# A change to a kernel

A Trainium2 kernel in raw Bass. Each change is traced through the code before it is run; then its result is given, and at the end why.

## The inputs

From the reference program:

~~~python
kernel_name = 'mk_rec_standalone_d1_rec_r8_b88c2e'
~~~

The reference program's inputs, by name, type and shape:

~~~text
r_user: int32 [2048, 1]
r_item: int32 [2048, 3]
r_rec_his: int32 [2048, 200, 3]
L0_rec_table_user: float32 [6250, 64]
L0_rec_table_i1: float32 [1000, 32]
L0_rec_table_i2: float32 [1000, 32]
L0_rec_table_i3: float32 [1000, 32]
L0_rec_w_att1: float32 [36, 384]
L0_rec_b_att1: float32 [36]
L0_rec_w_att2: float32 [1, 36]
L0_rec_b_att2: float32 [1]
L0_rec_w1: float32 [200, 256]
L0_rec_b1: float32 [200]
L0_rec_a1: float32 [200]
L0_rec_g1: float32 [200]
L0_rec_be1: float32 [200]
L0_rec_w2: float32 [80, 200]
L0_rec_b2: float32 [80]
L0_rec_a2: float32 [80]
L0_rec_g2: float32 [80]
L0_rec_be2: float32 [80]
L0_rec_w3: float32 [1, 80]
L0_rec_b3: float32 [1]
~~~

## The kernel

This version passes the check below. Parts that the changes do not touch are left out, as marked.

~~~python
from contextlib import ExitStack
import concourse.bass as bass
# ... lines 3 to 8 stand in the diff
ACT = mybir.ActivationFunctionType
AX = mybir.AxisListType
FEAT = (1, 2, 0)
def build(nc, r_user, r_item, r_his, table_user, table_i1, table_i2, table_i3, w_att1, b_att1,
          w_att2, b_att2, w1, b1, a1, g1, be1, w2, b2, a2, g2, be2, w3, b3, out):
    B, HIST, NF = r_his.shape
    V, D = table_i1.shape
    VU, DU = table_user.shape
    HID = w_att1.shape[0]
    H1, H2 = w1.shape[0], w2.shape[0]
    tables = (table_i1, table_i2, table_i3)
    E = NF * D
# ... lines 21 to 27 stand in the diff
    HB = 8
    LP = LO + 1
    HJ, U, W = HB + NF * HI, NF * LP, NF * LO
    TILE, HALF = 128, 64
    TILES = B // TILE
# ... lines 33 to 39 stand in the diff
    assert HI * LO == V and HJ <= 128 and STEPS * 8 == TILE and 2 * POS == HIST
    with ExitStack() as ctx:
        def sb(name, shape, dt=F32):
            return ctx.enter_context(nc.sbuf_tensor(name, shape, dt))
        def pb(name, shape, dt=F32):
            return ctx.enter_context(nc.psum_tensor(name, shape, dt))
        def sem(name):
            return ctx.enter_context(nc.semaphore(name))
        scoretab_flat = sb("scoretab", [128, 2 * NF * HALF * 3 * LO], BF16)
        scoretab = scoretab_flat[:, :].rearrange("p (h j b k v) -> p h j b k v", h=2, j=NF, b=HALF, k=3)
        scores_flat = sb("scores_b", [HJ, TILE * 3 * LO], BF16)
# ... lines 51 to 77 stand in the diff
        minus_identb = sb("minus_identb", [128, 128], BF16)
        table_blk = sb("table_blk", [HJ, LO, NF, D])
        tableT = sb("tableT", [E + 1, LO, HJ])
# ... lines 81 to 96 left out
        userT = sb("userT", [DU, TILE])
# ... lines 98 to 107 left out
        par2 = sb("par2", [H2, 4])
# ... lines 109 to 114 stand in the diff
        probs = table_blk[0:1, :, :, :].rearrange("p l j e -> p (l j e)")[:, 0:B]
# ... lines 116 to 122 left out
        sel = pb("sel", [128, 4, 512])
# ... lines 124 to 129 stand in the diff
        item_ids_in = sem("item_ids_in")
# ... lines 131 to 135 left out
        const_ready = sem("const_ready")
# ... lines 137 to 139 left out
        mapq_ready = sem("mapq_ready")
# ... lines 141 to 156 stand in the diff
        score_ready = sem("score_ready")
# ... lines 158 to 160 left out
        wsum_full = sem("wsum_full")
# ... lines 162 to 164 left out
        scoretab_in = [sem(f"scoretab_in{c}") for c in range(5)]
# ... lines 166 to 168 left out
        task_full = sem("task_full")
        task_copied = sem("task_copied")
        dve_tail = sem("dve_tail")
        dve_tail_pre = sem("dve_tail_pre")
# ... lines 173 to 180 left out
        item_kept = sem("item_kept")
# ... lines 182 to 212 stand in the diff
            return IN_LAST if isinstance(t, int) and t == TILES - 1 else EVERY
        def tasks_start(t):
            if isinstance(t, int) and t == 0:
                return len(prologue)
# ... lines 217 to 222 stand in the diff
        split_at = {}
# ... lines 224 to 228 left out
        AHEAD = 2
# ... lines 230 to 236 left out
        def _(sp):
            def await_ge(signal, value):
                sp.wait_ge(signal, value)
                if not isinstance(value, int):
                    sp.sem_inc(sp_passed, 1)
# ... lines 242 to 248 left out
            sp.dma_start(w2col[0:HID, E:E + 1], w_att2.rearrange("o h -> h o")).then_inc(weights_in, 16)
            sp.dma_start(wd[0:HID, E:E + 1], b_att1.rearrange("(h o) -> h o", o=1)).then_inc(weights_in, 16)
            sp.dma_start(wd[HID:HID + 1, E:E + 1], b_att2.rearrange("(h o) -> h o", o=1)).then_inc(weights_in, 16)
            sp.wait_ge(blk_zero, 1)
            for j in range(NF):
# ... lines 254 to 276 stand in the diff
                if isinstance(t, int) and t == 0:
                    sp.wait_ge(scoretab_zero, b0 // HALF + 1)
                else:
                    await_ge(sel_full, SLOTS * t - (SLOTS - b1 // 4))
                hb, rows = b0 // HALF, slice(b0 % HALF, b0 % HALF + b1 - b0)
                for j in range(NF):
                    r = slice(hi_first(j), hi_first(j) + HI)
                    sp.dma_start(scoretab[r, hb, j, rows, :, :].rearrange("p b k v -> p (b k v)"),
                                 scores_b[r, b0:b1, :, :].rearrange("p b k v -> p (b k v)")
                                 ).then_inc(scoretab_in[c], 16)
            def keep_x1(t):
                await_ge(task_copied, task_before(t + 1, FIN_SLOT + PARTS) + 1)
                sp.dma_start(x1_rows[:, :, bass.ds(t * TILE, TILE)], x1_tile[:, :, :]).then_inc(x1_out, 16)
            def tile(t, last=False):
# ... lines 291 to 302 stand in the diff
                        keep_x1(t - 1)
                    if n == 11 and last:
                        sp.wait_ge(x1_out, 16 * (TILES - 2))
                        sp.wait_ge(scoretab_in[CHUNKS - 1], TILES * NF * 16)
# ... lines 307 to 315 stand in the diff
            with sp.Fori(1, TILES - 1) as t:
                tile(t)
            tile(TILES - 1, last=True)
            sp.wait_ge(head_copied, 8)
            sp.dma_start(out.rearrange("(o b) -> o b", o=1), probs).then_inc(out_done, 16)
            sp.wait_ge(out_done, 16)
        @block.gpsimd
        def _(pool):
            n_step = [0]
            def await_ge(signal, value):
                pool.wait_ge(signal, value)
                if not isinstance(value, int):
                    pool.sem_inc(pool_passed, 1)
            def chain(ins):
                n_step[0] += 1
                ins.then_inc(pool_step, 1)
                pool.wait_ge(pool_step, n_step[0])
# ... lines 333 to 370 left out
            def step(t, n, last=False):
                split(t, n)
                if n == 1 and not last:
                    await_ge(task_full, task_before(t, 0) + 1)
                    copy_item_ids(t + 2, 2 * t + 3)
                    gather_items((0,))
                if n == 2 and not last:
# ... lines 378 to 392 stand in the diff
            chain(pool.tensor_scalar(column, iota_lo[0:1, 0:LO], float(LO - MID), None, ALU.add))
# ... lines 394 to 399 stand in the diff
            for c in range(NF + 1):
                rows = V if c < NF else VU
                src = item_ids[:, :, FEAT[c]] if c < NF else user_ids[:, :]
# ... lines 403 to 421 left out
        def _(pe):
            def await_ge(signal, value):
# ... lines 424 to 451 stand in the diff
                for b in range(4):
# ... lines 453 to 459 stand in the diff
            def split_piece(r, piece, copied, first=False):
                o = split_bank(first, r)
                l0, l1 = ROUNDS[r]
                if piece in (1, 2):
                    await_ge(split_copied, copied)
# ... lines 465 to 475 left out
            def task(what, seq, t, part=0, parts_n=1):
# ... lines 477 to 506 left out
                elif name == "w1uT":
                    for m in range(2):
                        mm = pe.transpose(misc[0:DU, m * MH:(m + 1) * MH], w1_rows[:, m, 2 * E:2 * E + DU],
                                          identf[0:MH, 0:MH])
                elif name == "w2T":
                    for m in range(2):
# ... lines 513 to 523 stand in the diff
                                      identf[:, :])
                elif name == "query":
                    if isinstance(t, int) and t == 0:
                        await_ge(mapq_ready, 1)
                    mm = pe.matmul(misc[0:E + 1, 0:TILE], mapq[:, :], item_now[:, :], start=True, stop=True)
# ... lines 529 to 538 left out
                elif name == "layer1":
# ... lines 540 to 542 left out
                    for m in range(2):
# ... lines 544 to 546 left out
                        mm = pe.matmul(o, w1T[0:DU, 2, m, :], userT[:, :], start=False, stop=True)
# ... lines 548 to 554 stand in the diff
                    if end in here:
                        task("finish", task_before(t, end), t - 1, s - FIN_SLOT, PARTS)
# ... lines 557 to 567 stand in the diff
                    add_scores(t - 1, s - LAG + SLOTS)
                if s in split_at and not last:
                    r, piece = split_at[s]
# ... lines 571 to 577 stand in the diff
                for r in range(NR):
                    if stage == 0 and r == 0:
                        await_ge(task_copied, QUERY0)
# ... lines 581 to 588 stand in the diff
            with pe.Fori(0, (TILES - 2) // RUN) as run:
# ... lines 590 to 610 left out
        def _(act):
# ... lines 612 to 644 left out
            def task(what, seq, t):
# ... lines 646 to 657 left out
                elif name == "w1T":
                    ins = act.activation(w1T[:, 0:2, :, :].rearrange("p g m h -> p (g m h)"), misc[0:E, 0:4 * MH], ACT.Copy)
                elif name == "w1uT":
                    ins = act.activation(w1T[0:DU, 2, :, :].rearrange("p m h -> p (m h)"), misc[0:DU, 0:2 * MH], ACT.Copy)
# ... lines 662 to 675 stand in the diff
                    if not (isinstance(t, int) and t <= 1):
# ... lines 677 to 708 left out
            def scale_raw(h):
# ... lines 710 to 750 stand in the diff
                    if first <= s < first + NF:
# ... lines 752 to 757 stand in the diff
                    r, piece = split_at[s]
                    stage = piece if piece in (1, 2) else 0
                    if r == 0 and stage == 0:
# ... lines 761 to 780 stand in the diff
                for s in range(SLOTS):
# ... lines 782 to 812 left out
            for q in range(4):
                act.wait_ge(head_full, 4 + q + 1)
                act.activation(probs[:, q * 512:(q + 1) * 512], sel[0:1, q, :], ACT.Sigmoid,
# ... lines 816 to 836 stand in the diff
                if n == 0:
                    dve.wait_ge(task_copied, DIGITS0 if isinstance(t, int) and t == 0 else tasks_start(t))
                elif n == 8:
                    dve.wait_ge(task_copied, task_before(t, 3) + 1)
# ... lines 841 to 847 stand in the diff
                                  ALU.is_equal).then_inc(lo_ready, 1)
            def pick(t, s):
                k = t * SLOTS + s
# ... lines 851 to 858 stand in the diff
                dve.wait_ge(lo_ready, k + 1)
                dve.wait_ge(parts_ready, k + 1)
                if not (isinstance(k, int) and k < 2):
                    dve.wait_ge(wsum_full, 2 * k - 2)
                ins = dve.tensor_tensor(
# ... lines 864 to 868 left out
                ins.then_inc(scaled_ready, 1)
            def make_digits(h, op, taken):
                if op == 0:
                    dve.wait_ge(raw_f_ready, h + 1)
# ... lines 873 to 894 stand in the diff
                    make_digits(2 * t + 2, n - 5, task_before(t, 3) + 1)
                if 12 <= n <= 14 and not last:
                    make_digits(2 * t + 3, n - 12, task_before(t, 21) + 1)
                if n > 0:
# ... lines 899 to 911 stand in the diff
            dve.memset(tableT[E:E + 1, :, :], 0.0).then_inc(dve_tail_pre, 1)
            dve.memset(item_now[E:E + 1, :], 1.0)
            dve.wait_ge(dve_tail_pre, 3)
            dve.memset(tableT[E:E + 1, :, hi_first(NF - 1):HJ], 1.0).then_inc(blk_zero, 1)
            dve.wait_ge(weights_in, (NF + 3) * 16)
            flat = [wa[:, a, :, :].rearrange("p j e -> p (j e)") for a in range(4)]
            dve.tensor_tensor(wd[0:HID, 0:E], flat[1], flat[2], ALU.subtract).then_inc(attw_ready, 1)
# ... lines 919 to 945 stand in the diff
                step(0, n)
            with dve.Fori(1, TILES - 1) as t:
# ... lines 948 to 951 left out
            scale(TILES - 1, STEPS - 1)
            dve.wait_ge(x1_in, 16)
# ... lines 954 to 960 stand in the diff
                dve.wait_ge(dve_tail_pre, tail_n[0])
            def moments(x, rows, m0, m1, q0):
                for m in range(m0, m1):
                    for q in range(q0, 4):
                        ins = dve.bn_stats(stats[0:rows, m, q, :], x(m)[:, q * 512:(q + 1) * 512])
# ... lines 966 to 1012 left out
    rows = inputs["r_user"].shape[0]
# ... lines 1014 to 1017 left out
~~~

## The check

Each version is built for the chip and then run in the instruction-level simulator with its race detector on. The run must end, and the outputs must be finite and agree with the reference within bounds. A version can fail by a data race, a semaphore race, a deadlock, NaN or inf, wrong values, a read of memory that it has not written, or a refusal by the build. The simulator fills memory that was never written with NaN and refuses most reads of bytes that still belong to an earlier tile. The race detector takes semaphore waits and drains, with what follows from them, as order. Queue order serves between TensorE's matmuls and transposes, except in the row-tile case below; on another engine it does not order a compute instruction's write after an earlier compute instruction's read, whatever the distance. It also counts as data races, when nothing orders them, two engines on one PSUM bank and 32-partition quadrant, reads included; two matmuls from different row tiles of one tiling mode into one bank and quadrant; and two Pool instructions in which different Q7 cores both read or both write the same 16 partitions, the cores being counted from each operand's start partition. A wait on an engine's compute instruction covers its earlier compute instructions. Most reads of SBUF or PSUM bytes last written under another tensor's name are refused, padding included.

## Change 1, to the kernel above

~~~diff
--- before.py
+++ after.py
@@ -3,6 +3,7 @@
 from concourse import mybir
 F32 = mybir.dt.float32
 BF16 = mybir.dt.bfloat16
+FP16 = mybir.dt.float16
 I32 = mybir.dt.int32
 U32 = mybir.dt.uint32
 ALU = mybir.AluOpType
@@ -21,7 +22,7 @@
     EPS = 1e-8
     ROUND = 1.5 * 2.0 ** 23
     POS = HIST // 2
-    POSP = 112
+    BLK = 128
     HI, LO = 40, 25
     MID = LO // 2
     FAR = 2.0 ** 100
@@ -33,7 +34,12 @@
     STEPS = 16
     SLOTS = 32
     PER = 16
-    RING = 6
+    RING = 4
+    PIECES = 4
+    RUN4 = 16 // PIECES
+    KINDS = 4
+    ROWS_H = KINDS * NF
+    ONES = 0x3C003C00
     MH = H1 // 2
     ROUNDS = ((0, 4), (4, 8), (8, 12), (12, 16), (16, 19), (19, 22), (22, 25))
     NR = len(ROUNDS)
@@ -51,27 +57,30 @@
         scores_b = scores_flat[:, :].rearrange("p (b k v) -> p b k v", k=3, v=LO)
         wsum_ring = sb("wsum_ring", [128, 2, W, TILE // 4])
         weightsum = sb("weightsum", [128, 4, LO, TILE // 4])
-        onehot_hi = sb("onehot_hi", [POSP, RING, PER, HJ], BF16)
+        onehot_hi = sb("onehot_hi", [BLK, RING, PER, HJ], BF16)
         onehot_lo = sb("onehot_lo", [POS, 2, PER, NF, LP], BF16)
         scaled_lo = sb("scaled_lo", [POS, 2, PER, 3, U], BF16)
-        hiT = sb("hiT", [128, 4, PER * POSP + 128 - POSP], BF16)
+        hiT = sb("hiT", [HJ, RING, PER, BLK], BF16)
+        digit_rows = sb("digit_rows", [128, 2 * PER * POS], FP16)
+        distance = sb("distance", [128, 4, HJ], FP16)
+        distance_row = onehot_hi[0:1, :, :, :].rearrange("p r g m -> p (r g) m")[:, 0:ROWS_H + 1, :].bitcast(FP16)
+        high_row = sb("high_row", [1, 2, HI])
+        low_digits = sb("low_digits", [2 * HALF, KINDS, NF, POS], FP16)
+        identh = sb("identh", [128, 128], FP16)
         score_j = sb("score_j", [POS, 2, PER, NF])
         score_2 = sb("score_2", [POS, PER])
         score = sb("score", [POS, PER])
         score_r = sb("score_r", [POS, PER])
         parts = sb("parts", [POS, 2, PER, 3, 2], BF16)
-        digits = sb("digits", [POS, 2, 2, 2 * HALF, NF, 2], BF16)
-        far_rows = sb("far_rows", [1, 3, LO], BF16)
+        digits = sb("digits", [POS, 2, 2 * HALF, NF, 2], BF16)
+        far_rows = sb("far_rows", [1, 4, LO], BF16)
         far = sb("far", [HB, NF, LO], BF16)
         raw = sb("raw", [2 * HALF, POS * NF], I32)
         raw_f = sb("raw_f", [2 * HALF, POS * NF])
         digit_hi = sb("digit_hi", [2 * HALF, POS * NF], BF16)
-        centre = sb("centre", [POS, 1])
         offset = sb("offset", [2 * HALF, 1])
         far_column = sb("far_column", [1, LO])
-        digits_b = sb("digits_b", [2 * HALF, 2, POS * NF], BF16)
         iota_i = sb("iota_i", [POS, HI], I32)
-        iota_hi = sb("iota_hi", [POS, HI], BF16)
         iota_lo = sb("iota_lo", [POS, LP], BF16)
         identf = sb("identf", [128, 128])
         identb = sb("identb", [128, 128], BF16)
@@ -109,6 +118,7 @@
         b3s = sb("b3s", [1, 1])
         x1_tile = sb("x1_tile", [MH, 2, TILE])
         x1_rows = nc.dram_tensor("x1_rows", [MH, 2, B], F32).ap()
+        digit_store = nc.dram_tensor("digit_store", [2 * TILES, ROWS_H, 2 * HALF, POS], FP16).ap()
         stats = raw_f[:, 0:72].rearrange("p (m q s) -> p m q s", m=3, q=4)
         mv = raw_f[:, 72:78].rearrange("p (m s) -> p m s", m=3)
         dice = raw_f[:, 80:104].rearrange("p (m s) -> p m s", m=3)
@@ -124,6 +134,9 @@
         wsum_ps = pb("wsum_ps", [128, 2, 512])
         acc = pb("acc", [128, 512])
         misc = pb("misc", [128, 512])
+        sel_flat = sel[:, :, :].rearrange("p q c -> p (q c)")
+        dist = sel[:, 3, 0:RUN4 * POS]
+        SEL_AT = (512 - 6 * W, 1024 - 2 * W)
         weights_in = sem("weights_in")
         tables_in = sem("tables_in")
         small_in = sem("small_in")
@@ -141,16 +154,24 @@
         ids_ready = sem("ids_ready")
         raw_f_ready = sem("raw_f_ready")
         digit_hi_ready = sem("digit_hi_ready")
-        digits_b_ready = sem("digits_b_ready")
+        digits_ready = sem("digits_ready")
+        squares_ready = sem("squares_ready")
+        rows_out = sem("rows_out")
+        rows_in = [sem(f"rows_in{q}") for q in range(4)]
+        distance_row_zero = sem("distance_row_zero")
+        distance_row_made = sem("distance_row_made")
+        distance_zero = sem("distance_zero")
+        distance_in = sem("distance_in")
+        digit_rows_set = sem("digit_rows_set")
+        dist_full = sem("dist_full")
+        dist_copied = sem("dist_copied")
+        hi_in = [sem(f"hi_in{i}") for i in range(RING)]
+        pads_zero = sem("pads_zero")
         bias_ready = sem("bias_ready")
-        hi_ready = sem("hi_ready")
         lo_ready = sem("lo_ready")
-        hiT_in = [sem(f"hiT_in{i}") for i in range(4)]
-        rim_zero = sem("rim_zero")
         x1_out = sem("x1_out")
         x1_in = sem("x1_in")
         sel_full = sem("sel_full")
-        lo_rows_ready = sem("lo_rows_ready")
         far_made = sem("far_made")
         far_in = sem("far_in")
         far_zero = sem("far_zero")
@@ -182,31 +203,25 @@
         out_done = sem("out_done")
         def hi_first(j):
             return HB + j * HI
-        def ring_slot(n):
-            return n % 5 if n < STEPS - 1 else RING - 1
-        def sums_before(k, n):
-            return 2 * k - (8 if 5 <= n < STEPS - 1 else 10 if n < 5 else 2 * STEPS - 2)
-        def ring_used(k, n):
-            return not isinstance(k, int) or sums_before(k, n) > 0
-        prologue = (["attw"] + [("tableT", i) for i in range(7)] + [("digit", 1, 0), ("digit", 0, 0), "item", "query",
+        prologue = (["attw"] + [("tableT", i) for i in range(7)] + [("digit", 0), "item", "query",
                                                                     "w1T", "w1uT", "w2T"])
-        DIGITS0 = prologue.index(("digit", 0, 0)) + 1
+        DIGITS0 = prologue.index(("digit", 0)) + 1
         ITEM0 = prologue.index("item") + 1
         QUERY0 = prologue.index("query") + 1
         def bank(seq):
             b = sel[:, seq % 4, :] if isinstance(seq, int) and seq < len(prologue) else misc[:, :]
-            return b, b.bitcast(BF16)
+            return b, b.bitcast(FP16)
         def split_bank(first, r):
-            banks = [acc[:, :], misc[:, :], wsum_ps[:, 0, :]] + [sel[:, i, :] for i in range(4)]
+            banks = [acc[:, :], misc[:, :]] + [wsum_ps[:, i, :] for i in range(2)] + [sel[:, i, :] for i in range(3)]
             n = ROUNDS[r][1] - ROUNDS[r][0]
             return (banks[r] if first else acc[:, :])[:, 0:n * TILE].rearrange("p (b l) -> p b l", l=n)
         FIN = ["finish", "layer1"]
         PARTS = 7
         FIN_SLOT = 9
-        EVERY = {0: "item", 1: "query", 2: ("digit", 1, 1), 3: ("digit", 0, 1), FIN_SLOT + PARTS - 1: "finish",
-                 FIN_SLOT + PARTS: "layer1", 19: "userT", 20: ("digit", 1, 0), 21: ("digit", 0, 0)}
+        EVERY = {0: "item", 1: "query", 3: ("digit", 1), FIN_SLOT + PARTS - 1: "finish",
+                 FIN_SLOT + PARTS: "layer1", 19: "userT", 21: ("digit", 0)}
         IN_FIRST = {s: w for s, w in EVERY.items() if w not in FIN}
-        IN_LAST = {s: w for s, w in EVERY.items() if w not in ("item", "query", ("digit", 1, 0), ("digit", 0, 0))}
+        IN_LAST = {s: w for s, w in EVERY.items() if w not in ("item", "query", ("digit", 0))}
         def tasks_of(t):
             if isinstance(t, int) and t == 0:
                 return IN_FIRST
@@ -217,6 +232,7 @@
             return (t - 1) * len(EVERY) + (len(prologue) + len(IN_FIRST))
         def task_before(t, slot):
             return tasks_start(t) + sorted(tasks_of(t)).index(slot)
+        DISTANCE_OPS = 8 * NF + 2
         LAST_FIN = tasks_start(TILES - 1) + len(IN_LAST)
         ROWS = (0, 16, 32, 64, 96, 128)
         CHUNKS = len(ROWS) - 1
@@ -254,23 +270,41 @@
                 src = tables[FEAT[j]]
                 sp.dma_start(table_blk[hi_first(j):hi_first(j) + HI, :, j, :],
                              src.rearrange("(h l) e -> h l e", l=LO)).then_inc(tables_in, 16)
-            sp.wait_ge(far_made, 3)
+            sp.wait_ge(distance_row_made, DISTANCE_OPS)
+            sp.wait_ge(distance_zero, 1)
+            for q in range(4):
+                sp.dma_start(distance[32 * q:32 * q + ROWS_H + 1, q, :], distance_row[:, :, :]).then_inc(distance_in, 16)
+            sp.wait_ge(far_made, 4)
             for j in range(NF):
                 sp.dma_start(far[0:1, j, :], far_rows[:, 0, :]).then_inc(far_in, 16)
+                sp.dma_start(far[HB - 1:HB, j, :], far_rows[:, 3, :]).then_inc(far_in, 16)
                 sp.dma_start(far[1 + 2 * j:2 + 2 * j, j, :], far_rows[:, 1, :]).then_inc(far_in, 16)
                 sp.dma_start(far[2 + 2 * j:3 + 2 * j, j, :], far_rows[:, 2, :]).then_inc(far_in, 16)
             def load_rows(h):
-                await_ge(digits_b_ready, 2 * h)
+                await_ge(digits_ready, 2 * h)
                 sp.dma_start(raw[:, :], his_rows[bass.ds(h * 2 * HALF, 2 * HALF), :]).then_inc(raw_in, 16)
+            def store_digits(h):
+                await_ge(squares_ready, h + 1)
+                sp.dma_start(digit_store[bass.ds(h, 1), :, :, :].rearrange("o r p l -> p (o r) l"),
+                             low_digits[:, :, :, :].rearrange("p k f l -> p (k f) l")).then_inc(rows_out, 16)
+            def load_digit_rows(t, hb, q):
+                h = 2 * t + hb
+                if q == 0:
+                    await_ge(rows_out, 16 * (h + 1))
+                if isinstance(t, int) and t == 0 and hb == 0:
+                    sp.wait_ge(digit_rows_set, 1)
+                else:
+                    await_ge(dist_full, PIECES * (8 * (h - 1) + 2 * q + 2))
+                sp.dma_start(digit_rows[32 * q:32 * q + ROWS_H, :],
+                             digit_store[bass.ds(h, 1), :, 32 * q:32 * q + 32, :].rearrange("o r p l -> (o r) (p l)")
+                             ).then_inc(rows_in[q], 16)
             def turn_hi(t, n):
                 k = t * STEPS + n
-                await_ge(hi_ready, k + 1)
-                await_ge(lo_rows_ready, k + 1)
-                if not (isinstance(k, int) and k < 4):
-                    await_ge(sel_full, 2 * k - 6)
-                sp.dma_start(hiT[:, n % 4, 0:PER * POSP].rearrange("p (g l) -> p g l", g=PER),
-                             onehot_hi[:, ring_slot(n), :, :].rearrange("p g h -> p (g h)"), transpose=True
-                             ).then_inc(hiT_in[n % 4], 16)
+                await_ge(dist_copied, PIECES * (k + 1))
+                if not (isinstance(k, int) and k < RING):
+                    await_ge(wsum_full, 2 * (k - RING) + 2)
+                sp.dma_start(onehot_hi[:, n % RING, :, :], hiT[:, n % RING, :, :].rearrange("p g l -> p (g l)"),
+                             transpose=True).then_inc(hi_in[n % RING], 16)
             def place_scores(t, c):
                 await_ge(split_copied, SPLIT_DONE * (t + 1))
                 b0, b1 = ROWS[c], ROWS[c + 1]
@@ -291,12 +325,20 @@
                 for n in range(STEPS):
                     if n == 14 and not last:
                         place_scores(t + 1, 0)
-                    if n + AHEAD < STEPS:
-                        turn_hi(t, n + AHEAD)
+                    if n + 1 < STEPS:
+                        turn_hi(t, n + 1)
                     elif not last:
-                        turn_hi(t + 1, n + AHEAD - STEPS)
+                        turn_hi(t + 1, 0)
                     if n < 2:
                         place_scores(t, 3 + n)
+                    if n == 1:
+                        store_digits(2 * t + 1)
+                    if 3 <= n <= 6:
+                        load_digit_rows(t, 1, n - 3)
+                    if n == 10 and not last:
+                        store_digits(2 * t + 2)
+                    if n >= 12 and not last:
+                        load_digit_rows(t + 1, 0, n - 12)
                     if n in (2, 9) and not last:
                         load_rows(2 * t + 2 + n // 9)
                     if n == 11 and not last and not (isinstance(t, int) and t == 0):
@@ -307,9 +349,11 @@
                         sp.dma_start(x1[:, :, 0:(TILES - 2) * TILE], x1_rows[:, :, 0:(TILES - 2) * TILE]).then_inc(x1_in, 16)
                     if n >= 14 and not last:
                         place_scores(t + 1, n - 13)
+            store_digits(0)
             load_rows(1)
-            for n in range(AHEAD):
-                turn_hi(0, n)
+            for q in range(4):
+                load_digit_rows(0, 0, q)
+            turn_hi(0, 0)
             for c in range(3):
                 place_scores(0, c)
             tile(0)
@@ -378,15 +422,34 @@
                     gather_items((1, 2))
                 if n == 3:
                     if not (isinstance(t, int) and t == 0):
-                        await_ge(task_full, tasks_start(t) - 2)
+                        await_ge(task_full, tasks_start(t) - 1)
                     gather_users(t, 2 * t + (3 if last else 4))
             chain(pool.memset(identf[:, :], 0.0))
             chain(pool.affine_select(out=identf[:, :], in_=identf[:, :], compare_op=ALU.not_equal, fill=1.0,
                                      base=0, pattern=[[-1, 128]], channel_multiplier=1))
             pool.tensor_copy(identb[:, :], identf[:, :]).then_inc(const_ready, 1)
+            pool.tensor_copy(identh[:, :], identf[:, :]).then_inc(const_ready, 1)
             pool.tensor_scalar(minus_identb[:, :], identf[:, :], -1.0, None, ALU.mult).then_inc(const_ready, 1)
             chain(pool.iota(iota_i[:, :], pattern=[[1, HI]], base=1, channel_multiplier=0))
-            chain(pool.tensor_copy(iota_hi[:, :], iota_i[:, :]))
+            chain(pool.tensor_copy(high_row[:, 0, :], iota_i[0:1, :]))
+            chain(pool.tensor_tensor(high_row[:, 1, :], high_row[:, 0, :], high_row[:, 0, :], ALU.mult))
+            pool.wait_ge(distance_row_zero, 1)
+            one = distance_row[:, ROWS_H, :]
+            for j in range(NF):
+                f = FEAT[j]
+                dm, low, dm2, low2 = (distance_row[:, k * NF + f, :] for k in range(KINDS))
+                r, a, b = slice(hi_first(j), hi_first(j) + HI), slice(1 + 2 * j, 2 + 2 * j), slice(2 + 2 * j, 3 + 2 * j)
+                pool.tensor_scalar(dm[:, r], high_row[:, 0, :], 2.0, None, ALU.mult).then_inc(distance_row_made, 1)
+                pool.memset(dm2[:, r], -1.0).then_inc(distance_row_made, 1)
+                pool.tensor_scalar(one[:, r], high_row[:, 1, :], -1.0, 1.0, ALU.mult, ALU.add
+                                   ).then_inc(distance_row_made, 1)
+                pool.memset(low[:, a], 1.0).then_inc(distance_row_made, 1)
+                pool.memset(one[:, a], float(LO)).then_inc(distance_row_made, 1)
+                pool.memset(low2[:, b], 1.0).then_inc(distance_row_made, 1)
+                pool.memset(low[:, b], 2.0 * (LO - MID)).then_inc(distance_row_made, 1)
+                pool.memset(one[:, b], float((LO - MID) ** 2)).then_inc(distance_row_made, 1)
+            pool.memset(one[:, 0:1], 1.0).then_inc(distance_row_made, 1)
+            pool.memset(one[:, HB - 1:HB], 1.0).then_inc(distance_row_made, 1)
             chain(pool.iota(iota_i[:, 0:LP], pattern=[[1, LP]], base=-LO, channel_multiplier=0))
             chain(pool.tensor_copy(iota_lo[:, :], iota_i[:, 0:LP]))
             column = far_column[:, :]
@@ -394,6 +457,7 @@
             chain(pool.tensor_tensor(far_rows[:, 0, :], column, column, ALU.mult))
             pool.tensor_scalar(far_rows[:, 0, :], far_rows[:, 0, :], -FAR, None, ALU.mult).then_inc(far_made, 1)
             pool.tensor_scalar(far_rows[:, 1, :], column, 2.0 * FAR, None, ALU.mult).then_inc(far_made, 1)
+            pool.tensor_scalar(far_rows[:, 3, :], column, -2.0 * MID * FAR, None, ALU.mult).then_inc(far_made, 1)
             chain(pool.memset(ids_u[:, TILES:TILES + 1, :].bitcast(F32), 0.0))
             pool.sem_inc(const_ready, 1)
             await_ge(item_ids_in, 16)
@@ -424,28 +488,42 @@
                 pe.wait_ge(signal, value)
                 if not isinstance(value, int):
                     pe.sem_inc(pe_passed, 1)
-            def hi_columns(s4, g):
-                return onehot_hi[0:POS, s4, g, :]
-            def read_scores(t, s):
+            def measure(t, n, i):
+                k = t * STEPS + n
+                q = n % 8 // 2
+                if n % 2 == 0 and i == 0:
+                    await_ge(rows_in[q], 16 * (2 * t + n // 8 + 1))
+                if not (isinstance(k, int) and k == 0 and i == 0):
+                    await_ge(dist_copied, PIECES * k + i)
+                at = (n % 2) * PER * POS + i * RUN4 * POS
+                pe.matmul(dist, distance[:, q, :], digit_rows[:, at:at + RUN4 * POS],
+                          start=True, stop=True).then_inc(dist_full, 1)
+            def read_scores(t, s, own):
                 k = t * SLOTS + s
-                if s % 2 == 0:
-                    pe.wait_ge(hiT_in[s // 2 % 4], 16 * (t * (STEPS // 4) + s // 8 + 1))
-                if 4 * s in ROWS:
-                    pe.wait_ge(scoretab_in[ROWS.index(4 * s)], (t + 1) * (NF * 16))
-                if not (isinstance(k, int) and k < 2):
-                    pe.wait_ge(score_ready, k - 1)
-                for c in range(8):
+                if own:
+                    pe.wait_ge(dist_copied, PIECES * (t * STEPS + s // 2) + 2 * (s % 2) + 2)
+                    if 4 * s in ROWS:
+                        pe.wait_ge(scoretab_in[ROWS.index(4 * s)], (t + 1) * (NF * 16))
+                    if not (isinstance(k, int) and k < 2):
+                        pe.wait_ge(score_ready, k - 1)
+                elif not (isinstance(k, int) and k < 1):
+                    pe.wait_ge(score_ready, k)
+                shared = range(0, 2) if s % 2 else range(6, 8)
+                for c in [c for c in range(8) if (c in shared) != own]:
                     b = (s % 16) * 4 + c // 2
-                    o = sel[:, 2 * (s % 2) + c // 4, (c % 4) * W:(c % 4 + 1) * W].rearrange("p (j v) -> p j v", j=NF)
+                    o = sel_flat[:, SEL_AT[s % 2] + c * W:SEL_AT[s % 2] + (c + 1) * W].rearrange("p (j v) -> p j v", j=NF)
                     g = (s % 2) * 8 + c
-                    rows = hiT[0:HJ, s // 2 % 4, g * POSP:g * POSP + 128]
+                    rows = hiT[:, s // 2 % RING, g, :]
                     for i in range(3):
                         mm = pe.matmul(o, rows, scoretab[0:HJ, s // 16, :, b, i, :],
                                        start=(i == 0), stop=(i == 2))
-                mm.then_inc(sel_full, 1)
+                if not own:
+                    mm.then_inc(sel_full, 1)
             def add_scores(t, s):
                 k = t * SLOTS + s
                 n = s // 2
+                if s % 2 == 0:
+                    await_ge(hi_in[n % RING], 16 * (t * (STEPS // RING) + n // RING + 1))
                 pe.wait_ge(scaled_ready, t * STEPS + n + 1)
                 if not (isinstance(k, int) and k < 2):
                     pe.wait_ge(wsum_copied, k - 1)
@@ -453,7 +531,7 @@
                     for i in range(6):
                         g = (s % 2) * 8 + 2 * b + i // 3
                         mm = pe.matmul(wsum_ps[:, s % 2, b * W:(b + 1) * W].rearrange("p (j v) -> p j v", j=NF),
-                                       hi_columns(ring_slot(n), g),
+                                       onehot_hi[0:POS, n % RING, g, :],
                                        scaled_lo[:, n % 2, g, i % 3, :].rearrange("p (j v) -> p j v", j=NF)[:, :, 0:LO],
                                        start=(i == 0), stop=(i == 5))
                 mm.then_inc(wsum_full, 1)
@@ -513,11 +591,10 @@
                         mm = pe.transpose(misc[0:MH, m * H2:(m + 1) * H2], w2_rows[:, m * MH:(m + 1) * MH],
                                           identf[0:H2, 0:H2])
                 elif name == "digit":
-                    hb, kind = what[2], what[1]
-                    await_ge(digits_b_ready, (t * 2 + hb) * 2 + 2 - kind)
-                    src = digits_b[:, kind, :].rearrange("p (l f) -> p f l", f=NF)
+                    await_ge(digits_ready, (t * 2 + what[1]) * 2 + 2)
                     for j in range(NF):
-                        mm = pe.transpose(misc_b[0:POS, 2 * j * HALF:(2 * j + 2) * HALF], src[:, FEAT[j], :], identb[:, :])
+                        mm = pe.transpose(misc_b[0:POS, 2 * j * HALF:(2 * j + 2) * HALF], low_digits[:, 1, FEAT[j], :],
+                                          identh[:, :])
                 elif name == "item":
                     await_ge(item_rows_in, (t + 1) * (NF * 16))
                     mm = pe.transpose(misc[0:E, 0:TILE], item_rows[:, :, :].rearrange("p j e -> p (j e)"),
@@ -548,7 +625,11 @@
                 if part == parts_n - 1:
                     mm.then_inc(task_full, 1)
             def slot(t, s, last=False):
-                read_scores(t, s)
+                ahead = s // 2 + AHEAD
+                at = (t, ahead) if ahead < STEPS else (t + 1, ahead - STEPS)
+                if ahead < STEPS or not last:
+                    measure(*at, 2 * (s % 2))
+                read_scores(t, s, True)
                 here = tasks_of(t)
                 if FIN_SLOT <= s < FIN_SLOT + PARTS:
                     end = FIN_SLOT + PARTS - 1
@@ -557,11 +638,13 @@
                 elif s in here:
                     what = here[s]
                     of = t
-                    if what in ("item", "query", ("digit", 1, 0), ("digit", 0, 0)):
+                    if what in ("item", "query", ("digit", 0)):
                         of = t + 1
                     elif what == "layer1":
                         of = t - 1
                     task(what, task_before(t, s), of)
+                if ahead < STEPS or not last:
+                    measure(*at, 2 * (s % 2) + 1)
                 if s >= LAG:
                     add_scores(t, s - LAG)
                 elif not (isinstance(t, int) and t == 0):
@@ -571,7 +654,8 @@
                     if r == 0 and piece == "first":
                         await_ge(task_copied, task_before(t, 1) + 1)
                     split_piece(r, piece, SPLIT_DONE * (t + 1) + (3 * r + (piece if piece in (1, 2) else 0)))
-            pe.wait_ge(const_ready, 1)
+                read_scores(t, s, False)
+            pe.wait_ge(const_ready, 2)
             for seq, what in enumerate(prologue):
                 task(what, seq, 0)
             for stage in range(3):
@@ -581,8 +665,13 @@
                     if stage == 0 and r == 3:
                         await_ge(task_copied, len(prologue))
                     if stage == 1 and r == 0:
-                        pe.wait_ge(const_ready, 2)
+                        pe.wait_ge(const_ready, 3)
                     split_piece(r, stage if stage else "all", NR * (stage - 1) + r + 1 if stage else 0, first=True)
+                if stage < AHEAD:
+                    if stage == 0:
+                        pe.wait_ge(distance_in, 4 * 16)
+                    for i in range(PIECES):
+                        measure(0, stage, i)
             pe.wait_ge(split_copied, 3 * NR)
             for s in range(SLOTS):
                 slot(0, s)
@@ -662,14 +751,11 @@
                 elif name == "w2T":
                     ins = act.activation(w2T[:, :, :].rearrange("p m h -> p (m h)"), misc[0:MH, 0:2 * H2], ACT.Copy)
                 elif name == "digit":
-                    kind, hb = what[1], what[2]
+                    hb = what[1]
                     if not (isinstance(t, int) and t == 0):
-                        if kind == 1:
-                            act.wait_ge(hi_ready, (t - 1) * STEPS + 8 * hb + 8)
-                        else:
-                            act.wait_ge(lo_ready, (t - 1) * STEPS + 8 * hb + 8)
+                        act.wait_ge(lo_ready, (t - 1) * STEPS + 8 * hb + 8)
                     src = misc_b[0:POS, 0:2 * NF * HALF]
-                    ins = act.activation(digits[:, hb, kind, :, :, :].rearrange("p g j d -> p j g d"),
+                    ins = act.activation(digits[:, hb, :, :, :].rearrange("p g j d -> p j g d"),
                                          src.rearrange("p (j g) -> p j g", j=NF).unsqueeze(3)
                                          .to_broadcast([POS, NF, 2 * HALF, 2]), ACT.Copy)
                 elif name == "item":
@@ -710,41 +796,40 @@
                 act.wait_ge(raw_in, 16 * (h + 1))
                 act.activation(raw_f[:, :], raw[:, :], ACT.Identity, bias=offset[:, :], scale=1.0 / LO
                                ).then_inc(raw_f_ready, 1)
-            def lo_rows(t, n):
+            def square_digits(h):
+                act.wait_ge(digits_ready, 2 * (h + 1))
+                act.activation(low_digits[:, 2:4, :, :], low_digits[:, 0:2, :, :], ACT.Square).then_inc(squares_ready, 1)
+            def place_hi(t, n, i):
                 k = t * STEPS + n
-                hb, g0 = n // 8, (n % 8) * PER
-                if n in (0, 8):
-                    if isinstance(t, int) and t == 0 and n == 0:
-                        act.wait_ge(task_copied, DIGITS0)
-                    elif n == 0:
-                        act.wait_ge(task_copied, tasks_start(t))
+                if i == 0:
+                    if isinstance(k, int) and k < RING:
+                        act.wait_ge(pads_zero, 1)
                     else:
-                        act.wait_ge(task_copied, task_before(t, 3) + 1)
-                if ring_used(k, n):
-                    act.wait_ge(wsum_full, sums_before(k, n))
-                low = digits[:, hb, 0, g0:g0 + PER, :, 0]
-                rows = onehot_hi[0:POS, ring_slot(n), :, 1:1 + 2 * NF].rearrange("p g (j i) -> p g j i", i=2)
-                act.activation(rows[:, :, :, 0], low, ACT.Identity, bias=centre[:, :])
-                act.activation(rows[:, :, :, 1], low, ACT.Square, bias=centre[:, :]).then_inc(lo_rows_ready, 1)
+                        act.wait_ge(sel_full, 2 * (k - RING) + 2)
+                        act.wait_ge(hi_in[n % RING], 16 * (t * (STEPS // RING) + n // RING))
+                act.wait_ge(dist_full, PIECES * k + i + 1)
+                act.activation(hiT[:, n % RING, RUN4 * i:RUN4 * (i + 1), 0:POS],
+                               dist.rearrange("p (g l) -> p g l", g=RUN4), ACT.Relu).then_inc(dist_copied, 1)
             def slot(t, s, last=False):
+                ahead = s // 2 + AHEAD
+                at = (t, ahead) if ahead < STEPS else (t + 1, ahead - STEPS)
+                if ahead < STEPS or not last:
+                    place_hi(*at, 2 * (s % 2))
                 here = tasks_of(t)
                 if s in here:
                     what = here[s]
                     of = t
-                    if what in ("item", "query", ("digit", 1, 0), ("digit", 0, 0)):
+                    if what in ("item", "query", ("digit", 0)):
                         of = t + 1
                     elif what in FIN:
                         of = t - 1
                     task(what, task_before(t, s), of)
+                if ahead < STEPS or not last:
+                    place_hi(*at, 2 * (s % 2) + 1)
                 if s >= LAG:
                     copy_sums(t, s - LAG)
                 elif not (isinstance(t, int) and t == 0):
                     copy_sums(t - 1, s - LAG + SLOTS)
-                ahead = s // 2 + AHEAD
-                if s % 2 == 0 and ahead < STEPS:
-                    lo_rows(t, ahead)
-                elif s % 2 == 0 and not last:
-                    lo_rows(t + 1, ahead - STEPS)
                 if s in (4, 5, 6) and not (isinstance(t, int) and t == 0):
                     collect_sums(t - 1, 3, s - 4)
                 for w, first in enumerate((16, 20, 28)):
@@ -752,6 +837,10 @@
                         collect_sums(t, w, s - first)
                 if s in (8, 23) and not last:
                     scale_raw(2 * t + 2 + s // 23)
+                if s == 1:
+                    square_digits(2 * t + 1)
+                if s == 18 and not last:
+                    square_digits(2 * t + 2)
                 if s == SLOTS - 2 and not last and not (isinstance(t, int) and t == 0):
                     act.wait_ge(x1_out, 16 * t)
                 if s in split_at and split_at[s][1] != "first" and not last:
@@ -761,20 +850,22 @@
                         for c in range(CHUNKS):
                             act.wait_ge(scoretab_in[c], (t + 1) * (NF * 16))
                     split_copy(r, stage, SPLIT_DONE * (t + 1) + (3 * r + stage + 1))
-            act.wait_ge(bias_ready, 2)
+            act.wait_ge(bias_ready, 1)
             scale_raw(0)
+            square_digits(0)
             act.wait_ge(blk_zero, 2)
             for seq, what in enumerate(prologue[:QUERY0]):
                 task(what, seq, 0)
             act.wait_ge(small_in, 16 * N_SMALL)
             for seq in range(QUERY0, len(prologue)):
                 task(prologue[seq], seq, 0)
-            for n in range(AHEAD):
-                lo_rows(0, n)
             scale_raw(1)
             for stage in range(3):
                 for r in range(NR):
                     split_copy(r, stage, NR * stage + r + 1, first=True)
+                if stage < AHEAD:
+                    for i in range(PIECES):
+                        place_hi(0, stage, i)
             for s in range(SLOTS):
                 slot(0, s)
             with act.Fori(1, TILES - 1) as t:
@@ -816,21 +907,6 @@
                                bias=b3s[:, :]).then_inc(head_copied, 1)
         @block.vector
         def _(dve):
-            def onehot_high(t, n):
-                k = t * STEPS + n
-                hb, g0 = n // 8, (n % 8) * PER
-                if n == 0:
-                    dve.wait_ge(task_copied, DIGITS0 - 1 if isinstance(t, int) and t == 0 else tasks_start(t) - 1)
-                elif n == 8:
-                    dve.wait_ge(task_copied, task_before(t, 2) + 1)
-                if ring_used(k, n):
-                    dve.wait_ge(wsum_full, sums_before(k, n))
-                dve.tensor_tensor(onehot_hi[0:POS, ring_slot(n), :, HB:].rearrange("p g (j v d) -> p g j v d", j=NF, d=2),
-                                  digits[:, hb, 1, g0:g0 + PER, :, :].unsqueeze(3)
-                                  .to_broadcast([POS, PER, NF, HI // 2, 2]),
-                                  iota_hi[:, :].rearrange("p (v d) -> p v d", d=2).unsqueeze(1).unsqueeze(1)
-                                  .to_broadcast([POS, PER, NF, HI // 2, 2]),
-                                  ALU.is_equal).then_inc(hi_ready, 1)
             def onehot_low(t, n):
                 k = t * STEPS + n
                 hb, g0 = n // 8, (n % 8) * PER
@@ -841,7 +917,7 @@
                 if not (isinstance(k, int) and k < 2):
                     dve.wait_ge(scaled_ready, k - 1)
                 dve.tensor_tensor(onehot_lo[:, n % 2, :, :, :].rearrange("p q j (v d) -> p (q j) v d", d=2),
-                                  digits[:, hb, 0, g0:g0 + PER, :, :].rearrange("p g j d -> p (g j) d").unsqueeze(2)
+                                  digits[:, hb, g0:g0 + PER, :, :].rearrange("p g j d -> p (g j) d").unsqueeze(2)
                                   .to_broadcast([POS, PER * NF, LP // 2, 2]),
                                   iota_lo[:, :].rearrange("p (v d) -> p v d", d=2).unsqueeze(1)
                                   .to_broadcast([POS, PER * NF, LP // 2, 2]),
@@ -851,8 +927,8 @@
                 n = s // 2
                 g0 = (s % 2) * 8
                 dve.wait_ge(sel_full, k + 1)
-                dve.tensor_reduce(score_j[:, n % 2, g0:g0 + 8, :].rearrange("p (q c) j -> p q (c j)", q=2),
-                                  sel[0:POS, 2 * (s % 2):2 * (s % 2) + 2, 0:4 * W].rearrange("p q (c v) -> p q c v", v=LO),
+                dve.tensor_reduce(score_j[:, n % 2, g0:g0 + 8, :].rearrange("p c j -> p (c j)"),
+                                  sel_flat[0:POS, SEL_AT[s % 2]:SEL_AT[s % 2] + 8 * W].rearrange("p (c v) -> p c v", v=LO),
                                   AX.X, ALU.max).then_inc(score_ready, 1)
             def scale(t, n):
                 k = t * STEPS + n
@@ -873,22 +949,22 @@
                     dve.tensor_scalar(digit_hi[:, :], raw_f[:, :], ROUND, ROUND - 1.0, ALU.add, ALU.subtract
                                       ).then_inc(digit_hi_ready, 1)
                 elif op == 1:
+                    dve.wait_ge(digit_hi_ready, h + 1)
+                    if not (isinstance(h, int) and h == 0):
+                        dve.wait_ge(rows_out, 16 * h)
+                    first = raw[:, :].rearrange("p (l f) -> p l f", f=NF)[:, :, 0:1].to_broadcast([2 * HALF, POS, NF])
+                    dve.scalar_tensor_tensor(low_digits[:, 0, :, :].rearrange("p f l -> p l f"), first, 1.0,
+                                             digit_hi[:, :].rearrange("p (l f) -> p l f", f=NF), ALU.min, ALU.mult
+                                             ).then_inc(digits_ready, 1)
+                else:
                     if not (isinstance(taken, int) and taken == 0):
                         dve.wait_ge(task_full, taken)
-                    dve.wait_ge(digit_hi_ready, h + 1)
-                    first = raw[:, :].rearrange("p (l f) -> p l f", f=NF)[:, :, 0:1].to_broadcast([2 * HALF, POS, NF])
-                    dve.scalar_tensor_tensor(digits_b[:, 1, :].rearrange("p (l f) -> p l f", f=NF), first, 1.0,
-                                             digit_hi[:, :].rearrange("p (l f) -> p l f", f=NF), ALU.min, ALU.mult
-                                             ).then_inc(digits_b_ready, 1)
-                else:
-                    dve.scalar_tensor_tensor(digits_b[:, 0, :], digit_hi[:, :], -float(LO), raw[:, :], ALU.mult, ALU.add
-                                             ).then_inc(digits_b_ready, 1)
+                    dve.scalar_tensor_tensor(low_digits[:, 1, :, :].rearrange("p f l -> p l f"),
+                                             digit_hi[:, :].rearrange("p (l f) -> p l f", f=NF), -float(LO),
+                                             raw[:, :].rearrange("p (l f) -> p l f", f=NF), ALU.mult, ALU.add
+                                             ).then_inc(digits_ready, 1)
             def step(t, n, last=False):
                 pick(t, 2 * n)
-                if n + AHEAD < STEPS:
-                    onehot_high(t, n + AHEAD)
-                elif not last:
-                    onehot_high(t + 1, n + AHEAD - STEPS)
                 onehot_low(t, n)
                 pick(t, 2 * n + 1)
                 if 5 <= n <= 7 and not last:
@@ -899,13 +975,14 @@
                     scale(t, n - 1)
                 elif not (isinstance(t, int) and t == 0):
                     scale(t - 1, STEPS - 1)
-            dve.memset(centre[:, :], float(LO - MID)).then_inc(bias_ready, 1)
             dve.memset(offset[:, :], -float(MID) / LO).then_inc(bias_ready, 1)
             dve.memset(w2col[:, :], 0.0).then_inc(dve_tail_pre, 1)
             dve.memset(wd[:, :], 0.0).then_inc(dve_tail_pre, 1)
             dve.wait_ge(dve_tail_pre, 2)
             dve.memset(w2col[:, E:E + 1], 1.0).then_inc(attw_ready, 1)
+            dve.memset(distance_row[:, :, :], 0.0).then_inc(distance_row_zero, 1)
             dve.memset(table_blk[:, :, :, :], 0.0).then_inc(blk_zero, 1)
+            dve.memset(distance[:, :, :].rearrange("p q m -> p (q m)").bitcast(F32), 0.0).then_inc(distance_zero, 1)
             dve.memset(far[:, :, :], 0.0).then_inc(far_zero, 1)
             dve.wait_ge(far_zero, 1)
             dve.memset(far_rows[:, 2, :], -FAR).then_inc(far_made, 1)
@@ -919,27 +996,22 @@
             dve.tensor_tensor(flat[0], flat[0], flat[2], ALU.add).then_inc(attw_ready, 1)
             for op in range(3):
                 make_digits(0, op, 0)
-            dve.memset(onehot_hi[96:POSP, :, :, :], 0.0).then_inc(rim_zero, 1)
-            dve.memset(hiT[:, :, PER * POSP:], 0.0).then_inc(dve_tail_pre, 1)
-            dve.wait_ge(rim_zero, 1)
-            dve.memset(onehot_hi[0:POS, :, :, 0:1], 1.0)
-            dve.memset(onehot_hi[0:POS, :, :, HB - 1:HB], 0.0).then_inc(dve_tail_pre, 1)
+            dve.memset(digit_rows[:, :].bitcast(U32), ONES).then_inc(digit_rows_set, 1)
+            dve.memset(hiT[:, :, :, POS:BLK].rearrange("p r g l -> p (r g) l").bitcast(F32), 0.0).then_inc(pads_zero, 1)
             dve.wait_ge(vcol_ready, 1)
             dve.wait_ge(const_ready, 2)
             dve.tensor_scalar(mapq[0:E, 0:E], identf[0:E, 0:E], vcol[:, 1:2], None, ALU.mult).then_inc(mapq_ready, 1)
             for hb in range(2):
                 dve.memset(scoretab_flat[:, hb * W * 3 * HALF:(hb + 1) * W * 3 * HALF].bitcast(F32), 0.0
                            ).then_inc(scoretab_clear, 1)
-            dve.wait_ge(far_in, 3 * NF * 16)
+            dve.wait_ge(far_in, 4 * NF * 16)
             dve.wait_ge(scoretab_clear, 2)
             for hb in range(2):
                 for j in range(NF):
                     ins = dve.tensor_copy(scoretab[0:HB, hb, j, :, 0, :],
                                           far[:, j, :].unsqueeze(1).to_broadcast([HB, HALF, LO]))
                 ins.then_inc(scoretab_zero, 1)
-            dve.wait_ge(const_ready, 3)
-            for n in range(AHEAD):
-                onehot_high(0, n)
+            dve.wait_ge(const_ready, 4)
             for op in range(3):
                 make_digits(1, op, DIGITS0)
             for n in range(STEPS):
@@ -954,7 +1026,7 @@
             for m in range(2):
                 for q in range(EARLY):
                     dve.bn_stats(stats[0:MH, m, q, :], x1[:, m, q * 512:(q + 1) * 512])
-            tail_n = [5]
+            tail_n = [3]
             def chain(ins):
                 tail_n[0] += 1
                 ins.then_inc(dve_tail_pre, 1)
~~~

### Trace

1. The hunks in order.
 - Names: FP16, BLK=128, RING=4, PIECES=4, RUN4=4, ROWS_H=12 (KINDS 4 × NF 3), ONES.
 - SBUF: `hiT` becomes [128,4,16,128], and `onehot_hi` becomes the transpose destination. `digit_rows`, `distance`, `distance_row` (a view of `onehot_hi`), `high_row`, `low_digits` and `identh` are new. `far_rows` has 4 rows.
 - DRAM and PSUM: `digit_store`; `dist` in sel bank 3; `SEL_AT` packs the scores into banks 0 to 2.
 - Semaphores: `digits_ready`, `squares_ready`, `rows_out`, `rows_in[4]`, `distance_*`, `dist_full`, `dist_copied`, `hi_in[4]`, `pads_zero`.
 - Task tables: one digit task per half. `split_bank` moves to acc, misc, wsum 0-1 and sel 0-2.
 - SP: distance loads, far row 7, `store_digits`, `load_digit_rows`, reversed `turn_hi`.
 - Pool: builds the distance row and a fourth far row.
 - PE: `measure`, and `read_scores` in two parts.
 - ACT: `square_digits`, `place_hi`. DVE: digits as fp16, `onehot_high` removed, new memsets.

2. Constants. HJ = 8+3·40 = 128, W = 75. POS is printed as HIST//2 and had to fit in 112; with `r_rec_his` [2048, 200, 3] it is 100. `SEL_AT` = (62, 874). Even slots put c=0..5 in columns 62..511 (bank 0) and c=6,7 in 512..661 (bank 1). Odd slots put c=0,1 in 874..1023 (bank 1) and c=2..7 in 1024..1473 (bank 2). No chunk crosses a bank edge.

3. Can a PE write meet a DVE read in bank 1? The own part waits `score_ready, k - 1` and touches only bank 0 or 2. The shared part waits `score_ready, k`, so pick k-1 has left bank 1. At k=1 the own part writes bank 2 while pick 0 reads banks 0 and 1. That is closed by these two waits.

4. `dist`, bank 3. `measure` waits `dist_copied, PIECES * k + i` and `place_hi` waits `dist_full, PIECES * k + i + 1`, so they alternate strictly. In the prologue, tasks with seq%4==3 use bank 3, but stage 0, r==3 waits `task_copied, len(prologue)` before the first measure. Splits now avoid bank 3. No conflict.

5. Arithmetic. Column m of a high block gives 2md - d² + 1 - m² = 1-(m-d)², and Relu turns this into a one-hot. A zero digit gives 1-m² ≤ 0. Entries reach -1599, which fp16 holds exactly. The low column gives low+25, where the earlier one gave low+13; the extra 12 is cancelled by `-2.0 * MID * FAR` in far row 7, driven by column HB-1 = 1. The third column gives low²+26·low+169 = (low+13)². Low lies in -25..-1, so Relu clips nothing. Values hold.

6. Counts. Pool raises `distance_row_made` 8·3+2 = 26 = `DISTANCE_OPS`. `far_made` gets 1+3 = 4, `far_in` gets 4·3·16. `const_ready` is 1 identb, 2 identh, 3 minus, 4 at `sem_inc`, and the waits 2, 3 and 4 match. `distance_in` 4·16 matches. All agree.

7. `distance_row` aliases `onehot_hi`, the same tensor. The first transpose into it waits `dist_copied` 4, which follows from PE's wait on `distance_in` 64, so its readers have finished. The direction of the transpose, out[l,g,h] = in[h,g·128+l], mirrors the earlier use. The padding of `hiT` is cleared before `pads_zero`. Legal and ordered.

8. Prologue liveness. SP stores half 0 after `squares_ready` 1, which ACT gives right after `scale_raw(0)`. PE's measure(0,0,0) needs `rows_in[0]` 16, and SP's load needs only `rows_out` 16 and `digit_rows_set` 1. DVE's `make_digits(1, 1)` needs `rows_out` 16. No cycle appears in the printed lines.

9. `digit_rows`: who writes and who reads? SP writes `digit_rows[32 * q:32 * q + ROWS_H, :]`, all 3200 columns, for q=0..3, each raising its own `rows_in[q]`. PE reads `pe.matmul(dist, distance[:, q, :], digit_rows[:, at:at + RUN4 * POS]`, all 128 partitions whatever q is. The zeros of `distance` remove the other groups from the sum, but their bytes are still operands being read.

10. Is the first trip ordered? SP issues q=0,1,2,3 in a row: partitions 0-11, 32-43, 64-75 and 96-107. PE at k=0, i=0 waits `distance_in` 64 and `rows_in[0]` 16. It then reads partitions 0..127, columns 0..399. The q=1 DMA writes partitions 32-43 over the same columns and signals only `rows_in[1]`, which PE awaits first at n=2. Could `rows_in[0]` cover q=1? The Trainium skill's DMA page says completion is not in order even for one issuing engine, and q=1 is issued later anyway. Could the writes wait for the read? In tile 0, hb 0 they wait only `rows_out` 16 (q=0) and `digit_rows_set`. Neither direction is ordered.

11. Middle trip, h=1. SP at n=3 has passed turn_hi(0,4), which needs `dist_copied` 20. It then starts q=0 with `dist_full` ≥ 4·(0+0+2) = 8. PE's measure k=5 starts at `dist_copied` 20 too, with `rows_in[2]` already met, and reads partitions 0-11 among the rest. The q=0 DMA is awaited only at k=8. Measures of k=5, 6 and 7 are therefore unordered against that write. The `dist_full` bound protects measures only up to the last one that selects group q, not the later ones reading its partitions. The same holds in tile t for q=0..2 of each half, up to the last half.

12. Does this alter values? The DVE fill with ones makes old bytes finite, and old digits are finite as well, so zero weights hide them. NaN does not arise here and results would stay right; the fault is the unordered access itself.

13. Other places. `low_digits` kind 0 and its squares are rewritten after `rows_out, 16 * h`, and kind 1 after the digit transpose as well (`task_full, taken`). `hiT` reuse waits both `sel_full` and `hi_in`. `onehot_hi` reuse waits `wsum_full` 2(k-4)+2. These close.

14. Weighing: steps 10 and 11 give overlapping bytes of `digit_rows` with a DMA write and a TensorE read that no semaphore chain joins, on every schedule and already at the first measure. No build refusal, deadlock or wrong value precedes it in the printed lines. The forecast is a data race reported on `digit_rows`.

Verdict before the run: it fails with a data race (chance of passing: 6 in 100).

### Result

The version failed with a data race.

~~~text
RaceCondition: Single-core race (core 0)
READ(digit_rows) without proper synchronization with prior op WRITE(digit_rows) that updates rows_in1 to 16, but this READ only waited on rows_in1 >= 0. The prior op is SDMA packets on HWDGE queue of SP (qSPDynamicHW) engines 0,1,2,3,4,5,6,7,8,9,10,11 (#30 on engine 0).
Prior Instruction I-92 :  SP DMACopy wait:S[digit_rows_set]>=1 out=[dt.float16@digit_rows_set+102400:[[3200, 12], [1, 3200]]] in=[dt.float16@digit_store_set+3200:[[12800, 12], [1, 3200]]] queue=qSPDynamicHW mode=Copy oob_is_err=True cce_op=AluOpType.bypass single_packet=False ant_dge_precooked=True  update:S[rows_in1]+=16
Current Instruction I-1769 :  PE Matmult wait:S[rows_in0]>=16 out=[dt.float32@sel_set+1536:[[2048, 128], [1, 400]]] in=[dt.float16@digit_rows_set:[[3200, 128], [1, 400]], dt.float16@distance_set:[[512, 128], [1, 128]]] start_tensor_calc=True stop_tensor_calc=True tile_size=(128, 128) tile_position=(0, 0)  update:S[dist_full]++1
  Fil
~~~

## Trying a fix

Steps 9 to 11 found this. READ(digit_rows) is I-1769, a 128-partition matmul awaiting only `rows_in[0]`; WRITE is I-92, whose offset 102400 is 32·3200, thus q=1. The repair limits both operands to group q's 13 rows, which `rows_in[q]` and the existing `dist_full` bound already cover.

~~~diff
--- before.py
+++ after.py
@@ -497,5 +497,6 @@
                     await_ge(dist_copied, PIECES * k + i)
                 at = (n % 2) * PER * POS + i * RUN4 * POS
-                pe.matmul(dist, distance[:, q, :], digit_rows[:, at:at + RUN4 * POS],
+                r = slice(32 * q, 32 * q + ROWS_H + 1)
+                pe.matmul(dist, distance[r, q, :], digit_rows[r, at:at + RUN4 * POS],
                           start=True, stop=True).then_inc(dist_full, 1)
             def read_scores(t, s, own):
~~~

Each measure now reads twelve digit rows and the ones row of its own group, so loads of other groups touch none of its bytes, while reloads of its own wait for its last piece. The sum only loses zero products. The new risk is four row tiles writing bank 3, but the alternation of `dist_full` and `dist_copied` orders every pair. The build's handling of start partition 96 and a later hidden fault remain possible. Chance of passing: 68 in 100.

The patched version passed the check.

The run confirms that narrowing both operands ends the race, with start partition 96 accepted; the patched version was not run on a chip. The patch cures the fault and gives up no overlap of the loads with the measures. The cause's "which `rows_in[q]` and the existing `dist_full` bound already cover" is too wide for `distance`, which `distance_in` covers. The ones row is covered by `rows_in[q]` only because SP waits for `digit_rows_set` before it issues the loads. No other printed place needs mending.

## Why change 1 failed

The deciding rule comes from the check: a DMA write and an engine's read of the same bytes need waits or drains that order them, whatever weight the other operand gives those bytes. Before the change nothing had to protect these lines, for `digit_rows` did not exist and DVE built the high one-hots from `digits`.

On a chip the race is real as timing, since the Trainium skill says only the DMA's full completion count means that its data has landed. By the code the foreign rows are multiplied by zero, and both old bytes (the fill of ones or old digits) and new bytes are finite. The sums should therefore be unchanged; this was not run.

The trace in hindsight. Steps 9 and 10 decided it, and both hold. Step 11 is incomplete in "for q=0..2 of each half". In half 1 the q=3 load waits `dist_full` 4·(0+6+2) = 32, so measures k=0 to 7 are past. But k=8 and the measures right after it still read partitions 96 to 107, and `rows_in[3]` is next awaited at k=14, so q=3 races too. Step 11's numbers for q=0 (8, 20, k=5 to 7) recount correctly from the waits on `dist_full`, `dist_copied` and `rows_in`. `turn_hi` also waits on `wsum_full`, and `LAG`, which sets how far PE has measured by then, is left out; so the first k of each range (5 and 8) rests on lines that are not printed, while the next ones (6 and 9) do not for any small `LAG`. With 3200 columns the message also settles POS = 100. Step 12's claim of unchanged results stays not run. The patched version has neither the first-trip nor the later overlap.

To carry over. When one buffer is filled in partition groups with a semaphore each, check that every matmul reads only partitions whose group it has waited for, and that a group's reload waits for every matmul that reads its partitions; zero weights in the other operand do not remove the read.
